# A change to a kernel

A Trainium2 kernel in raw Bass. Each change is traced through the code before it is run; then its result is given, and at the end why.

## The inputs

The reference program's inputs, by name, type and shape:

~~~text
x: float32 [64, 128, 512]
ctx_2048: float32 [64, 128, 512]
mask_BxS2_bk0: bool [64, 128]
L0_ffn_G: float32 [512, 8]
L0_ffn_gate_w: float32 [8, 64, 512]
L0_ffn_up_w: float32 [8, 64, 512]
L0_ffn_down_w: float32 [8, 512, 64]
L0_ffn_lora_A: float32 [8, 16, 512]
L0_ffn_lora_B: float32 [8, 512, 16]
~~~

## The kernel

This version passes the check below. Parts that the changes do not touch are left out, as marked.

~~~python
from contextlib import ExitStack
import numpy as np
import concourse.bass as bass
from concourse import mybir
F32 = mybir.dt.float32
BF16 = mybir.dt.bfloat16
I32 = mybir.dt.int32
U32 = mybir.dt.uint32
U8 = mybir.dt.uint8
ALU = mybir.AluOpType
ACT = mybir.ActivationFunctionType
AX = mybir.AxisListType
B, S, D = 64, 128, 512
P = 128
KD = D // P
E, FE, R = 8, 64, 16
TOK = B * S
EPS = 1e-5
BIG = 1e30
SCALE = 1.0 / np.sqrt(float(D))
TB = 4
NB = B // TB
REGION = TOK + 2 * P
NOWHERE = E // 2 * REGION
ROWS = NOWHERE + P
SKIP = 1 << 20
XW, MEAN, RSTD, W1, ROW1, W2, ROW2, TOKEN = 520, 512, 513, 514, 515, 516, 517, 518
ZW, H_AT, META = 1028, D, 2 * D
NMETA = 4
NQ = TOK // P + E - 1
GU = 2 * FE + R
KG = FE + R
WE = KD * GU + D
SWEEP = B + 11
TICKS = 2 * (NQ + 2)
RX, RC, RE = 11, 5, 16
RI, RO = 8, 8
IDENT, BEFORE, BASE, SIGN, BLOCK0, STEP, IOTA, UPTO, PART, IDS = 0, 128, 256, 264, 272, 280, 288, 296, 360, 361
NCONST = IDS + TB
def xattn_moe(nc, x, cc, mask, wd, g, consts, out):
    with ExitStack() as stack:
        def sb_of(held, name, shape, dt=F32):
            return held.enter_context(nc.sbuf_tensor(name, [P] + shape, dt))
        def sb(name, shape, dt=F32):
            return sb_of(stack, name, shape, dt)
        def sem(name):
            return stack.enter_context(nc.semaphore(name))
        def bank(name):
            return stack.enter_context(nc.psum_tensor(name, [P, 512], F32))
        banks = [bank(f"bank{i}") for i in range(8)]
        xT_ps, sc_ps, pT_ps, h2T_ps = banks[0], banks[1], banks[2], banks[5]
        rd_ps, rt_ps = banks[3:5], banks[6:8]
# ... lines 53 to 55 left out
        g_sb = sb("g_sb", [KD, E])
        const_sb = sb("const_sb", [NCONST])
        ident = const_sb[:, IDENT:IDENT + P]
        before, ones = sb("before", [P], BF16), sb("ones", [P], BF16)
        nhalf, nhalf4 = sb("nhalf", [1]), sb("nhalf4", [TB])
        pad = sb("pad", [ZW])
        t1 = sb("t1", [2, KG])
        counts, blocks = sb("counts", [2, E], I32), sb("blocks", [2, E], I32)
        ends2, ends, past = sb("ends2", [2, E, E]), sb("ends", [2, E]), sb("past", [2, E])
# ... lines 65 to 67 left out
        table_i, fill_i = sb("table_i", [4, P], I32), sb("fill_i", [2 * E], I32)
        with ExitStack() as sweep:
            x_sb = sb_of(sweep, "x_sb", [RX, D])
            cc_sb = sb_of(sweep, "cc_sb", [RC, 2, D])
            mask_sb = sb_of(sweep, "mask_sb", [B, S], U8)
            bias, valid, offset = sb_of(sweep, "bias", [TB, S]), sb_of(sweep, "valid", [B]), sb_of(sweep, "offset", [TB])
            st1, mv1, var1, rstd1 = sb_of(sweep, "st1", [2, 6]), sb_of(sweep, "mv1", [2, TB, 2]), sb_of(sweep, "var1", [TB]), sb_of(sweep, "rstd1", [2, TB])
            xn, xnT = sb_of(sweep, "xn", [2, D]), sb_of(sweep, "xnT", [2, KD, P])
            masked, rowmin = sb_of(sweep, "masked", [2, S]), sb_of(sweep, "rowmin", [2, 1])
            prob, rowsum, rinv = sb_of(sweep, "prob", [2, S]), sb_of(sweep, "rowsum", [2, 1]), sb_of(sweep, "rinv", [2, 1])
            pT = sb_of(sweep, "pT", [2, S])
# ... lines 79 to 88 left out
        x1_rows = nc.dram_tensor("x1_rows", (ROWS, XW), F32).ap()
        z_rows = nc.dram_tensor("z_rows", (ROWS, ZW), F32).ap()
        out_rows = out.rearrange("b s d -> (b s) d")
        x_loaded = [sem(f"x_loaded{i}") for i in range(RX)]
        cc_loaded = [sem(f"cc_loaded{i}") for i in range(RC)]
        const_loaded, g_loaded, wd_loaded = map(sem, ("const_loaded", "g_loaded", "wd_loaded"))
        mask_loaded = [sem(f"mask_loaded{i}") for i in range(4)]
        set_up, pad_set, before_ready = sem("set_up"), sem("pad_set"), sem("before_ready")
        st1_done, mv1_ready, rstd1_step, xn_ready = map(sem, ("st1_done", "mv1_ready", "rstd1_step", "xn_ready"))
        xT_done, xnT_ready, scores_done = map(sem, ("xT_done", "xnT_ready", "scores_done"))
        valid_ready, offset_ready, bias_ready = sem("valid_ready"), sem("offset_ready"), sem("bias_ready")
        masked_ready, prob_ready, rinv_ready = map(sem, ("masked_ready", "prob_ready", "rinv_ready"))
        pT_done, pT_ready, readout_done, x1_ready = map(sem, ("pT_done", "pT_ready", "readout_done", "x1_ready"))
        st2_done, mv2_ready, rstd2_step, h2_ready = map(sem, ("st2_done", "mv2_ready", "rstd2_step", "h2_ready"))
        h2T_done, h2T_ready, logits_done = map(sem, ("h2T_done", "h2T_ready", "logits_done"))
        top_ready, which_ready, gap_ready, lexp_ready, hot_ready = map(sem, ("top_ready", "which_ready", "gap_ready", "lexp_ready", "hot_ready"))
        lsum_ready, linv_ready, count_done, place_step, row_ready, seen_ready = map(
            sem, ("lsum_ready", "linv_ready", "count_done", "place_step", "row_ready", "seen_ready"))
        x1_scattered = [sem(f"x1_scattered{i}") for i in range(RE // TB)]
        total_done, tab_step, table_ready, tabT_done, tabT_ready, fill_ready = map(
            sem, ("total_done", "tab_step", "table_ready", "tabT_done", "tabT_ready", "fill_ready"))
        padded1, padded2 = sem("padded1"), sem("padded2")
# ... lines 111 to 114 left out
                  "y_done", "meta_ready", "z_ready"))
        def stored_before(q, s):
            return 16 * len(range(s, q, RO))
        def in_sweep(t, stage):
            return 0 <= t - stage < B
        def in_tick(t, stage):
            k, q = divmod(t - stage, NQ + 2)
            return k * NQ + q if 0 <= k < 2 and q < NQ else None
        block = stack.enter_context(nc.Block())
        @block.sync
        def _(sp):
            def load_x(n):
                if n >= RX:
                    sp.wait_ge(x1_ready, n - RX + 1)
                sp.dma_start(x_sb[:, n % RX, :], x[n]).then_inc(x_loaded[n % RX], 16)
            def load_cc(n):
                if n >= RC:
                    sp.wait_ge(readout_done, n - RC + 1)
                sp.dma_start(cc_sb[:, n % RC, :, :], cc[n]).then_inc(cc_loaded[n % RC], 16)
            for n in range(4):
                load_x(n)
            sp.dma_start(const_sb[:], consts).then_inc(const_loaded, 16)
            quarter = B // 4
            for m in range(4):
                tiles = slice(m * quarter, (m + 1) * quarter)
                sp.dma_start(mask_sb[:, tiles, :], mask[tiles].partition_broadcast(P)).then_inc(mask_loaded[m], 16)
                if m == 0:
                    load_cc(0)
                    load_x(4)
                    load_cc(1)
                    load_x(5)
            load_cc(2)
            load_x(6)
            sp.dma_start(g_sb[:], g).then_inc(g_loaded, 16)
            for n in range(3, 5):
                load_cc(n)
                load_x(2 * n + 1)
                load_x(2 * n + 2)
            for n in range(5, B):
                if n + 6 < B:
                    load_x(n + 6)
                load_cc(n)
                if n % 4 == 0 and n // 4 - 2 in range(E):
                    e = n // 4 - 2
                    sp.dma_start(wd_sb[:, e, :], wd[:, e, :]).then_inc(wd_loaded, 16)
            def fill(rows, width, k, filled):
                for e in range(E):
                    at = sp.value_load(fill_i[0:1, k * E + e:k * E + e + 1], min_val=0, max_val=NOWHERE - P)
                    sp.dma_start(rows[bass.ds(at, P), :], pad[:, 0:width]).then_inc(filled, 16)
                sp.dma_start(rows[NOWHERE:NOWHERE + P, :], pad[:, 0:width]).then_inc(filled, 16)
            def load_block(q, rows, width):
                k, at = divmod(q, NQ)
                first = sp.value_load(table_i[0:1, 2 + k, at:at + 1], min_val=0, max_val=NOWHERE)
                if q >= RI:
                    sp.wait_ge(z_ready, q - RI + 1)
                sp.dma_start(bi[:, q % RI, 0:width], rows[bass.ds(first, P), :]).then_inc(block_loaded[q % RI], 16)
            sp.wait_ge(pad_set, 2)
            sp.wait_ge(fill_ready, 1)
            fill(x1_rows, XW, 0, padded1)
            sp.wait_ge(tabT_ready, 1)
            for i in range(RE // TB):
                sp.wait_ge(x1_scattered[i], 16 * RE * (B // RE) // (RE // TB))
            sp.wait_ge(padded1, 16 * (E + 1))
            for q in range(NQ):
                load_block(q, x1_rows, XW)
                if q == RI:
                    fill(z_rows, ZW, 1, padded2)
            sp.wait_ge(padded2, 16 * (E + 1))
            for s in range(RO):
                sp.wait_ge(block_stored[s], stored_before(NQ, s))
            for q in range(NQ, 2 * NQ):
                load_block(q, z_rows, ZW)
# ... lines 187 to 189 left out
        def _(pe):
            def turn_x(n):
                pe.wait_ge(xn_ready, n + 1)
                if n >= 1:
                    pe.wait_ge(xnT_ready, n)
                for k in range(KD):
                    mm = pe.transpose(xT_ps[:, k * P:(k + 1) * P], xn[:, n % 2, k * P:(k + 1) * P], ident)
                mm.then_inc(xT_done, 1)
            def scores(n):
                pe.wait_ge(xnT_ready, n + 1)
                pe.wait_ge(cc_loaded[n % RC], 16 * (n // RC + 1))
                if n >= 1:
                    pe.wait_ge(masked_ready, n)
                for k in range(KD):
                    mm = pe.matmul(sc_ps[:, 0:S], xnT[:, n % 2, k, :], cc_sb[:, n % RC, 1, k * S:(k + 1) * S], start=(k == 0), stop=(k == KD - 1))
                mm.then_inc(scores_done, 1)
            def turn_prob(n):
                pe.wait_ge(prob_ready, n + 1)
                if n >= 1:
                    pe.wait_ge(pT_ready, n)
                pe.transpose(pT_ps[:, 0:S], prob[:, n % 2, :], ident).then_inc(pT_done, 1)
            def readout(n):
                pe.wait_ge(pT_ready, n + 1)
                if n >= 2:
                    pe.wait_ge(x1_ready, n - 1)
                pe.matmul(rd_ps[n % 2][:], pT[:, n % 2, :], cc_sb[:, n % RC, 0, :], start=True, stop=True).then_inc(readout_done, 1)
            def turn_h2(n):
                pe.wait_ge(h2_ready, n + 1)
                if n >= 1:
                    pe.wait_ge(h2T_ready, n)
                for k in range(KD):
                    mm = pe.transpose(h2T_ps[:, k * P:(k + 1) * P], h2[:, n % 2, k * P:(k + 1) * P], ident)
                mm.then_inc(h2T_done, 1)
            def logits(n):
                m, b = divmod(n, TB)
                pe.wait_ge(h2T_ready, n + 1)
                if n == 0:
                    pe.wait_ge(g_loaded, 16)
                if b == 0 and m >= 2:
                    pe.wait_ge(place_step, 3 * (m - 2) + 1)
                for k in range(KD):
                    mm = pe.matmul(rt_ps[m % 2][:, b * E:(b + 1) * E], h2T[:, n % 2, k, :], g_sb[:, k, :], start=(k == 0), stop=(k == KD - 1))
                mm.then_inc(logits_done, 1)
            def rank(m):
                i, width = m % 2, 2 * E
                counted = rt_ps[i][:, 64:64 + TB * width]
                pe.wait_ge(hot_ready, m + 1)
                pe.wait_ge(seen_ready, m + 1)
                if m == 0:
                    pe.wait_ge(before_ready, 1)
                chosen = hot[:, i, 0:TB, :].rearrange("p b f -> p (b f)")
                pe.matmul(counted, before[:], chosen, start=True, stop=False)
                for back in range(1, TB):
                    pe.matmul(counted[:, back * width:], ones[:], chosen[:, 0:(TB - back) * width], start=False, stop=False)
                pe.matmul(counted, ones[:], hot[:, i, TB:TB + 1, :].broadcast_to([P, TB, width]), start=False, stop=True).then_inc(count_done, 1)
            pe.wait_ge(const_loaded, 16)
            for t in range(SWEEP):
                if in_sweep(t, 1):
                    scores(t - 1)
                if in_sweep(t, 2):
                    turn_prob(t - 2)
                if in_sweep(t, 5):
                    logits(t - 5)
                if in_sweep(t, 10) and (t - 10) % TB == 0:
                    rank((t - 10) // TB)
                if in_sweep(t, 2):
                    readout(t - 2)
                if in_sweep(t, 0):
                    turn_x(t)
                if in_sweep(t, 4):
                    turn_h2(t - 4)
            pe.wait_ge(seen_ready, NB + 1)
            pe.matmul(rt_ps[NB % 2][:, 0:2 * E], ones[:], hot[:, NB % 2, TB, :], start=True, stop=True).then_inc(total_done, 1)
            pe.wait_ge(table_ready, 1)
            for k in range(4):
# ... lines 265 to 278 left out
            def expert_at(q):
                k, at = divmod(q, NQ)
                return pe.value_load(table_i[0:1, k, at:at + 1], min_val=0, max_val=(E - 1) * WE)
# ... lines 282 to 314 left out
        def _(act):
            def keep_xT(n):
                act.wait_ge(xT_done, n + 1)
                if n >= 2:
                    act.wait_ge(scores_done, n - 1)
                act.copy(xnT[:, n % 2, :, :], xT_ps[:].rearrange("p (k s) -> p k s", k=KD)).then_inc(xnT_ready, 1)
            def keep_pT(n):
                act.wait_ge(pT_done, n + 1)
                if n >= 2:
                    act.wait_ge(readout_done, n - 1)
                act.activation(pT[:, n % 2, :], pT_ps[:, 0:S], ACT.Copy, scale=valid[:, n:n + 1]).then_inc(pT_ready, 1)
            def keep_h2T(n):
                act.wait_ge(h2T_done, n + 1)
                if n >= 2:
                    act.wait_ge(logits_done, n - 1)
                act.copy(h2T[:, n % 2, :, :], h2T_ps[:].rearrange("p (k s) -> p k s", k=KD)).then_inc(h2T_ready, 1)
            def normalise_x1(n):
                act.wait_ge(rstd2_step, 3 * n + 3)
                if n >= 2:
                    act.wait_ge(h2T_done, n - 1)
                act.activation(h2[:, n % 2, :], xe[:, n % RE, 0:D], ACT.Identity, scale=xe[:, n % RE, RSTD:RSTD + 1],
                               bias=shift2[:, n % 2, :]).then_inc(h2_ready, 1)
            def mask_bias(m):
                act.wait_ge(offset_ready, m + 1)
                if m >= 1:
                    act.wait_ge(masked_ready, TB * m)
                for b in range(TB):
                    copy = act.activation(bias[:, b, :], mask_sb[:, TB * m + b, :], ACT.Identity, scale=BIG, bias=offset[:, b:b + 1])
                copy.then_inc(bias_ready, 1)
            def softmax_exp(n):
                act.wait_ge(masked_ready, n + 1)
                if n >= 2:
                    act.wait_ge(pT_done, n - 1)
                    act.wait_ge(rinv_ready, n - 1)
                act.activation(prob[:, n % 2, :], masked[:, n % 2, :], ACT.Exp, scale=-1.0, bias=rowmin[:, n % 2, :],
                               accum_out=rowsum[:, n % 2, :]).then_inc(prob_ready, 1)
            def router_exp(m):
                act.wait_ge(gap_ready, m + 1)
                act.activation(lexp[:], lexp[:], ACT.Exp).then_inc(lexp_ready, 1)
            act.wait_ge(const_loaded, 16)
            act.copy(before[:], const_sb[:, BEFORE:BEFORE + P]).then_inc(before_ready, 1)
            for t in range(SWEEP):
                if in_sweep(t, 2):
                    keep_pT(t - 2)
                if in_sweep(t, 0) and t % TB == 0:
                    mask_bias(t // TB)
                if in_sweep(t, 1):
                    softmax_exp(t - 1)
                if in_sweep(t, 9) and (t - 9) % TB == 0:
                    router_exp((t - 9) // TB)
                if in_sweep(t, 3):
                    normalise_x1(t - 3)
                if in_sweep(t, 0):
                    keep_xT(t)
                if in_sweep(t, 4):
                    keep_h2T(t - 4)
            act.wait_ge(tabT_done, 1)
            act.copy(table_i[0:1, :, :], rt_ps[1][0:1, :].rearrange("p (k q) -> p k q", k=4)).then_inc(tabT_ready, 1)
            def keep_hT(q):
                act.wait_ge(hT_done, q + 1)
                if q >= 2:
                    act.wait_ge(gu_done, q - 1)
                act.copy(hT[:, q % 2, :, :], hT_ps[q % 2][:].rearrange("p (k s) -> p k s", k=KD)).then_inc(hT_ready, 1)
            def half_tanh(q):
                act.wait_ge(gu_done, q + 1)
# ... lines 380 to 396 left out
        def _(dve):
            def stats_x(n):
                m, b = divmod(n, TB)
                dve.wait_ge(x_loaded[n % RX], 16 * (n // RX + 1))
                if n >= 2:
                    dve.wait_ge(mv1_ready, n - 1)
                dve.bn_stats(st1[:, n % 2, :], x_sb[:, n % RX, :]).then_inc(st1_done, 1)
                if m >= 2:
                    dve.wait_ge(xn_ready, n - 2 * TB + 1)
                dve.wait_ge(st1_done, n + 1)
                dve.bn_aggr(mv1[:, m % 2, b, :], st1[:, n % 2, :]).then_inc(mv1_ready, 1)
            def any_valid(m):
                tiles = slice(TB * m, TB * m + TB)
                if m % (NB // 4) == 0:
                    dve.wait_ge(mask_loaded[m // (NB // 4)], 16)
                dve.tensor_reduce(valid[:, tiles], mask_sb[:, tiles, :], AX.X, ALU.max).then_inc(valid_ready, 1)
                dve.wait_ge(valid_ready, m + 1)
                if m >= 1:
                    dve.wait_ge(bias_ready, m)
                dve.tensor_scalar(offset[:], valid[:, tiles], -BIG, None, ALU.mult).then_inc(offset_ready, 1)
            def normalise_x(n):
                m, b = divmod(n, TB)
                dve.wait_ge(rstd1_step, 2 * m + 2)
                if n >= 2:
                    dve.wait_ge(xT_done, n - 1)
                dve.tensor_scalar(xn[:, n % 2, :], x_sb[:, n % RX, :], mv1[:, m % 2, b, 0:1], rstd1[:, m % 2, b:b + 1],
                                  ALU.subtract, ALU.mult).then_inc(xn_ready, 1)
            def mask_scores(n):
                dve.wait_ge(scores_done, n + 1)
                dve.wait_ge(bias_ready, n // TB + 1)
                if n >= 2:
                    dve.wait_ge(prob_ready, n - 1)
                dve.tensor_tensor_reduce(masked[:, n % 2, :], sc_ps[:, 0:S], bias[:, n % TB, :], -SCALE, 3e38, ALU.add, ALU.min,
                                         rowmin[:, n % 2, :]).then_inc(masked_ready, 1)
            def row_weights(n):
                dve.wait_ge(prob_ready, n + 1)
                if n >= 2:
                    dve.wait_ge(x1_ready, n - 1)
                dve.reciprocal(rinv[:, n % 2, :], rowsum[:, n % 2, :]).then_inc(rinv_ready, 1)
            def add_readout(n):
                m, b = divmod(n, TB)
                dve.wait_ge(rinv_ready, n + 1)
                dve.wait_ge(readout_done, n + 1)
                if n >= RE and b == 0:
                    slots = RE // TB
                    dve.wait_ge(x1_scattered[m % slots], 16 * TB * (m // slots))
                dve.scalar_tensor_tensor(out=xe[:, n % RE, 0:D], in0=rd_ps[n % 2][:], scalar=rinv[:, n % 2, :], in1=x_sb[:, n % RX, :],
                                         op0=ALU.mult, op1=ALU.add).then_inc(x1_ready, 1)
# ... lines 445 to 451 left out
            def slots_of(m):
                at = TB * m % RE
                return slice(at, at + TB)
# ... lines 455 to 468 left out
            def choose(m):
                dve.wait_ge(which_ready, m + 1)
                dve.tensor_tensor(hot[:, m % 2, 0:TB, :].rearrange("p b (k e) -> p b k e", k=2),
                                  which[:, :, 0:2].rearrange("p b (k o) -> p b k o", o=1).broadcast_to([P, TB, 2, E]),
                                  const_sb[:, IOTA:IOTA + E].rearrange("p (b k e) -> p b k e", b=1, k=1).broadcast_to([P, TB, 2, E]),
                                  ALU.is_equal).then_inc(hot_ready, 1)
                dve.tensor_tensor(lexp[:], top[:], top[:, :, 0:1].broadcast_to([P, TB, E]), ALU.subtract).then_inc(gap_ready, 1)
            def seen(m):
                dve.wait_ge(hot_ready, m + 1)
                with nc.allow_low_precision(reason="counts of at most B tokens are exact in bf16"):
                    dve.tensor_reduce(hot[:, 1 - m % 2, TB, :], hot[:, m % 2, :, :].rearrange("p b f -> p f b"), AX.X, ALU.add).then_inc(seen_ready, 1)
            def weigh(m):
                dve.wait_ge(lexp_ready, m + 1)
                dve.tensor_reduce(lsum[:], lexp[:], AX.X, ALU.add).then_inc(lsum_ready, 1)
                dve.wait_ge(lsum_ready, m + 1)
                dve.reciprocal(linv[:], lsum[:]).then_inc(linv_ready, 1)
                dve.wait_ge(linv_ready, m + 1)
                dve.scalar_tensor_tensor(out=xe[:, slots_of(m), W1:W2 + 1:2], in0=lexp[:, :, 0:2], scalar=0.5,
                                         in1=linv[:].rearrange("p (b o) -> p b o", o=1).broadcast_to([P, TB, 2]),
                                         op0=ALU.mult, op1=ALU.mult)
            def locate(m):
                ps = rt_ps[m % 2][:, 64:64 + 2 * E * TB].rearrange("p (b k e) -> p (b k) e", b=TB, k=2)
                base = const_sb[:, BASE:BASE + E].rearrange("p (b e) -> p b e", b=1).broadcast_to([P, 2 * TB, E])
                sign = const_sb[:, SIGN:SIGN + E].rearrange("p (b e) -> p b e", b=1).broadcast_to([P, 2 * TB, E])
                spots = place[:].rearrange("p b k e -> p (b k) e")
                dve.wait_ge(count_done, m + 1)
                if m >= 1:
                    dve.wait_ge(row_ready, m)
                dve.tensor_tensor(spots, ps, sign, ALU.mult).then_inc(place_step, 1)
                dve.wait_ge(place_step, 3 * m + 1)
                dve.tensor_tensor(spots, spots, base, ALU.add).then_inc(place_step, 1)
                dve.wait_ge(place_step, 3 * m + 2)
                dve.tensor_tensor(place[:], place[:], hot[:, m % 2, 0:TB, :].rearrange("p b (k e) -> p b k e", k=2), ALU.mult).then_inc(place_step, 1)
                dve.tensor_scalar(xe[:, slots_of(m), TOKEN].bitcast(I32), const_sb[:, IDS:IDS + TB], float(TB * P * m), None, ALU.add)
                dve.wait_ge(place_step, 3 * m + 3)
                with nc.allow_low_precision(reason="one row number and zeros, exact in float32"):
                    dve.tensor_reduce(xe[:, slots_of(m), ROW1:ROW2 + 1:2].bitcast(I32), place[:], AX.X, ALU.add).then_inc(row_ready, 1)
            dve.memset(hot[:, 0, TB, :], 0.0).then_inc(seen_ready, 1)
            for n in range(5):
                stats_x(n)
                if n == 3:
                    dve.wait_ge(const_loaded, 16)
                    any_valid(0)
                    normalise_x(0)
            for t in range(SWEEP):
                if in_sweep(t, -5):
                    stats_x(t + 5)
                if in_sweep(t, 1):
                    mask_scores(t - 1)
                if in_sweep(t, -1):
                    normalise_x(t + 1)
                if in_sweep(t, 9) and (t - 9) % TB == 0:
                    pick((t - 9) // TB)
                    choose((t - 9) // TB)
                    seen((t - 9) // TB)
                if in_sweep(t, 10) and (t - 10) % TB == 0:
                    weigh((t - 10) // TB)
                    locate((t - 10) // TB)
                if t % TB == 2 and t // TB + 1 < NB:
                    any_valid(t // TB + 1)
                if in_sweep(t, 2):
                    row_weights(t - 2)
                    add_readout(t - 2)
                    stats_x1(t - 2)
            def of_expert(at):
                return const_sb[:, at:at + E].rearrange("p (k e) -> p k e", k=1).broadcast_to([P, 2, E])
            total = rt_ps[NB % 2][:, 0:2 * E].rearrange("p (k e) -> p k e", k=2)
# ... lines 536 to 569 left out
            def normalise(q):
                i, o = q % RI, q % RO
                dve.wait_ge(block_loaded[i], 16 * (q // RI + 1))
                if q >= RO:
                    dve.wait_ge(block_stored[o], stored_before(q, o))
                dve.tensor_scalar(bo[:, o, H_AT:H_AT + D], bi[:, i, 0:D], bi[:, i, MEAN:MEAN + 1], bi[:, i, RSTD:RSTD + 1],
                                  ALU.subtract, ALU.mult).then_inc(h_ready, 1)
# ... lines 577 to 606 left out
                    normalise(t + 2)
        @block.gpsimd
        def _(pool):
            def rstd_x(m):
                pool.wait_ge(mv1_ready, TB * m + TB)
                if m >= 1:
                    pool.wait_ge(rstd1_step, 2 * m)
                pool.tensor_scalar(var1[:], mv1[:, m % 2, :, 1], EPS, None, ALU.add).then_inc(rstd1_step, 1)
                pool.wait_ge(rstd1_step, 2 * m + 1)
                if m >= 2:
                    pool.wait_ge(xn_ready, TB * (m - 1))
                pool.tensor_tensor(rstd1[:, m % 2, :], var1[:], nhalf4[:], ALU.pow).then_inc(rstd1_step, 1)
            def rstd_x1(n):
                at = xe[:, n % RE, RSTD:RSTD + 1]
                pool.wait_ge(mv2_ready, n + 1)
                if n >= 2:
                    pool.wait_ge(rstd2_step, 3 * (n - 1))
                pool.tensor_scalar(var2[:, n % 2, :], at, EPS, None, ALU.add).then_inc(rstd2_step, 1)
                pool.wait_ge(rstd2_step, 3 * n + 1)
                pool.tensor_tensor(at, var2[:, n % 2, :], nhalf[:], ALU.pow).then_inc(rstd2_step, 1)
                pool.wait_ge(rstd2_step, 3 * n + 2)
                if n >= 2:
                    pool.wait_ge(h2_ready, n - 1)
                pool.tensor_scalar(shift2[:, n % 2, :], xe[:, n % RE, MEAN:MEAN + 1], at, -1.0, ALU.mult, ALU.mult).then_inc(rstd2_step, 1)
            def scatter_x1(n):
                m = n // TB
                pool.wait_ge(row_ready, m + 1)
                pool.indirect_dma_start(
                    out=x1_rows[:, :], out_offset=bass.IndirectOffsetOnAxis(ap=xe[:, n % RE, ROW1:ROW1 + 1].bitcast(I32), axis=0),
                    in_=xe[:, n % RE, :], in_offset=None, bounds_check=ROWS - 1, oob_is_err=False).then_inc(x1_scattered[m % (RE // TB)], 16)
            def scatter_block(q, rows, nrows, width, at):
                o = q % RO
                pool.wait_ge(z_ready, q + 1)
                pool.wait_ge(meta_ready, q + 1)
                pool.indirect_dma_start(
                    out=rows, out_offset=bass.IndirectOffsetOnAxis(ap=bo[:, o, META + at:META + at + 1].bitcast(I32), axis=0),
                    in_=bo[:, o, 0:width], in_offset=None, bounds_check=nrows - 1, oob_is_err=False).then_inc(block_stored[o], 16)
            pool.memset(nhalf[:], -0.5)
            pool.memset(nhalf4[:], -0.5).then_inc(set_up, 1)
            pool.memset(xe[:, :, TOKEN + 1:XW], 0.0)
            pool.memset(ones[:], 1.0).then_inc(set_up, 1)
            pool.memset(pad[:], 0.0).then_inc(pad_set, 1)
            pool.wait_ge(set_up, 2)
            rstd_x(0)
            pool.wait_ge(pad_set, 1)
            pool.memset(pad[:, ROW2:ROW2 + 1].bitcast(I32), SKIP)
            pool.memset(pad[:, META + 1:META + 3].bitcast(I32), SKIP).then_inc(pad_set, 1)
            for t in range(SWEEP + 4):
                if t % TB == 2 and t // TB + 1 < NB:
                    rstd_x(t // TB + 1)
                if in_sweep(t, 2):
                    rstd_x1(t - 2)
                if in_sweep(t, 11):
                    scatter_x1(t - 11)
            for q in range(2 * NQ):
                if q < NQ:
                    scatter_block(q, z_rows[:, :], ROWS, ZW, 1)
                else:
                    scatter_block(q, out_rows, TOK, D, 2)
def kernel(x, ctx_2048, mask_BxS2_bk0, L0_ffn_G, L0_ffn_gate_w, L0_ffn_up_w, L0_ffn_down_w, L0_ffn_lora_A, L0_ffn_lora_B):
# ... lines 667 to 669 left out
    mask = np.asarray(mask_BxS2_bk0)
# ... lines 671 to 677 left out
    consts = np.zeros((P, NCONST), np.float32)
# ... lines 679 to 692 left out
    args = [nc.dram_tensor(n, a.shape, mybir.dt.from_np(a.dtype), kind="ExternalInput").ap() for n, a in arrays.items()]
    args.append(nc.dram_tensor("out_x", (B, S, D), F32, kind="ExternalOutput").ap())
# ... lines 695 to 697 left out
~~~

## The check

Each version is built for the chip and then run in the instruction-level simulator with its race detector on. The run must end, and the outputs must be finite and agree with the reference within bounds. A version can fail by a data race, a semaphore race, a deadlock, NaN or inf, wrong values, a read of memory that it has not written, or a refusal by the build. The simulator fills memory that was never written with NaN and refuses most reads of bytes that still belong to an earlier tile. The race detector takes semaphore waits and drains, with what follows from them, as order. Queue order serves between TensorE's matmuls and transposes, except in the row-tile case below; on another engine it does not order a compute instruction's write after an earlier compute instruction's read, whatever the distance. It also counts as data races, when nothing orders them, two engines on one PSUM bank and 32-partition quadrant, reads included; two matmuls from different row tiles of one tiling mode into one bank and quadrant; and two Pool instructions in which different Q7 cores both read or both write the same 16 partitions, the cores being counted from each operand's start partition. A wait on an engine's compute instruction covers its earlier compute instructions. Most reads of SBUF or PSUM bytes last written under another tensor's name are refused, padding included.

## Change 1, to the kernel above

~~~diff
--- before.py
+++ after.py
@@ -27,6 +27,7 @@
 XW, MEAN, RSTD, W1, ROW1, W2, ROW2, TOKEN = 520, 512, 513, 514, 515, 516, 517, 518
 ZW, H_AT, META = 1028, D, 2 * D
 NMETA = 4
+NPAD = 8
 NQ = TOK // P + E - 1
 GU = 2 * FE + R
 KG = FE + R
@@ -56,9 +57,9 @@
         g_sb = sb("g_sb", [KD, E])
         const_sb = sb("const_sb", [NCONST])
         ident = const_sb[:, IDENT:IDENT + P]
-        before, ones = sb("before", [P], BF16), sb("ones", [P], BF16)
+        before, ones, tile_of = sb("before", [P], BF16), sb("ones", [P], BF16), sb("tile_of", [B], BF16)
         nhalf, nhalf4 = sb("nhalf", [1]), sb("nhalf4", [TB])
-        pad = sb("pad", [ZW])
+        pad, zeros = sb("pad", [NPAD]), sb("zeros", [S])
         t1 = sb("t1", [2, KG])
         counts, blocks = sb("counts", [2, E], I32), sb("blocks", [2, E], I32)
         ends2, ends, past = sb("ends2", [2, E, E]), sb("ends", [2, E]), sb("past", [2, E])
@@ -69,9 +70,10 @@
         with ExitStack() as sweep:
             x_sb = sb_of(sweep, "x_sb", [RX, D])
             cc_sb = sb_of(sweep, "cc_sb", [RC, 2, D])
-            mask_sb = sb_of(sweep, "mask_sb", [B, S], U8)
-            bias, valid, offset = sb_of(sweep, "bias", [TB, S]), sb_of(sweep, "valid", [B]), sb_of(sweep, "offset", [TB])
+            mask_sb, any_sb = sb_of(sweep, "mask_sb", [S], U8), sb_of(sweep, "any_sb", [1])
+            bias, valid = sb_of(sweep, "bias", [S], BF16), sb_of(sweep, "valid", [B])
             st1, mv1, var1, rstd1 = sb_of(sweep, "st1", [2, 6]), sb_of(sweep, "mv1", [2, TB, 2]), sb_of(sweep, "var1", [TB]), sb_of(sweep, "rstd1", [2, TB])
+            neg1, shift1 = sb_of(sweep, "neg1", [TB]), sb_of(sweep, "shift1", [2, TB])
             xn, xnT = sb_of(sweep, "xn", [2, D]), sb_of(sweep, "xnT", [2, KD, P])
             masked, rowmin = sb_of(sweep, "masked", [2, S]), sb_of(sweep, "rowmin", [2, 1])
             prob, rowsum, rinv = sb_of(sweep, "prob", [2, S]), sb_of(sweep, "rowsum", [2, 1]), sb_of(sweep, "rinv", [2, 1])
@@ -92,18 +94,18 @@
         x_loaded = [sem(f"x_loaded{i}") for i in range(RX)]
         cc_loaded = [sem(f"cc_loaded{i}") for i in range(RC)]
         const_loaded, g_loaded, wd_loaded = map(sem, ("const_loaded", "g_loaded", "wd_loaded"))
-        mask_loaded = [sem(f"mask_loaded{i}") for i in range(4)]
+        mask_loaded = sem("mask_loaded")
         set_up, pad_set, before_ready = sem("set_up"), sem("pad_set"), sem("before_ready")
         st1_done, mv1_ready, rstd1_step, xn_ready = map(sem, ("st1_done", "mv1_ready", "rstd1_step", "xn_ready"))
         xT_done, xnT_ready, scores_done = map(sem, ("xT_done", "xnT_ready", "scores_done"))
-        valid_ready, offset_ready, bias_ready = sem("valid_ready"), sem("offset_ready"), sem("bias_ready")
+        any_ready, valid_done, valid_ready, bias_ready = map(sem, ("any_ready", "valid_done", "valid_ready", "bias_ready"))
         masked_ready, prob_ready, rinv_ready = map(sem, ("masked_ready", "prob_ready", "rinv_ready"))
         pT_done, pT_ready, readout_done, x1_ready = map(sem, ("pT_done", "pT_ready", "readout_done", "x1_ready"))
         st2_done, mv2_ready, rstd2_step, h2_ready = map(sem, ("st2_done", "mv2_ready", "rstd2_step", "h2_ready"))
         h2T_done, h2T_ready, logits_done = map(sem, ("h2T_done", "h2T_ready", "logits_done"))
         top_ready, which_ready, gap_ready, lexp_ready, hot_ready = map(sem, ("top_ready", "which_ready", "gap_ready", "lexp_ready", "hot_ready"))
-        lsum_ready, linv_ready, count_done, place_step, row_ready, seen_ready = map(
-            sem, ("lsum_ready", "linv_ready", "count_done", "place_step", "row_ready", "seen_ready"))
+        lsum_ready, linv_ready, count_done, signed_ready, place_step, row_ready, seen_ready, token_ready = map(
+            sem, ("lsum_ready", "linv_ready", "count_done", "signed_ready", "place_step", "row_ready", "seen_ready", "token_ready"))
         x1_scattered = [sem(f"x1_scattered{i}") for i in range(RE // TB)]
         total_done, tab_step, table_ready, tabT_done, tabT_ready, fill_ready = map(
             sem, ("total_done", "tab_step", "table_ready", "tabT_done", "tabT_ready", "fill_ready"))
@@ -115,6 +117,9 @@
                   "y_done", "meta_ready", "z_ready"))
         def stored_before(q, s):
             return 16 * len(range(s, q, RO))
+        norm_groups = [(0, 1), (1, TB)] + [(n, n + TB) for n in range(TB, B, TB)]
+        def norms_done(n):
+            return 4 * next(i + 1 for i, (lo, hi) in enumerate(norm_groups) if n < hi)
         def in_sweep(t, stage):
             return 0 <= t - stage < B
         def in_tick(t, stage):
@@ -131,25 +136,22 @@
                 if n >= RC:
                     sp.wait_ge(readout_done, n - RC + 1)
                 sp.dma_start(cc_sb[:, n % RC, :, :], cc[n]).then_inc(cc_loaded[n % RC], 16)
-            for n in range(4):
-                load_x(n)
-            sp.dma_start(const_sb[:], consts).then_inc(const_loaded, 16)
-            quarter = B // 4
-            for m in range(4):
-                tiles = slice(m * quarter, (m + 1) * quarter)
-                sp.dma_start(mask_sb[:, tiles, :], mask[tiles].partition_broadcast(P)).then_inc(mask_loaded[m], 16)
-                if m == 0:
-                    load_cc(0)
-                    load_x(4)
-                    load_cc(1)
-                    load_x(5)
+            load_x(0)
+            load_x(1)
+            load_x(2)
+            load_cc(0)
+            load_x(3)
+            load_x(4)
+            load_cc(1)
+            load_x(5)
             load_cc(2)
             load_x(6)
-            sp.dma_start(g_sb[:], g).then_inc(g_loaded, 16)
-            for n in range(3, 5):
-                load_cc(n)
-                load_x(2 * n + 1)
-                load_x(2 * n + 2)
+            load_cc(3)
+            load_x(7)
+            load_x(8)
+            load_cc(4)
+            load_x(9)
+            load_x(10)
             for n in range(5, B):
                 if n + 6 < B:
                     load_x(n + 6)
@@ -157,20 +159,17 @@
                 if n % 4 == 0 and n // 4 - 2 in range(E):
                     e = n // 4 - 2
                     sp.dma_start(wd_sb[:, e, :], wd[:, e, :]).then_inc(wd_loaded, 16)
-            def fill(rows, width, k, filled):
+            def pad_z():
                 for e in range(E):
-                    at = sp.value_load(fill_i[0:1, k * E + e:k * E + e + 1], min_val=0, max_val=NOWHERE - P)
-                    sp.dma_start(rows[bass.ds(at, P), :], pad[:, 0:width]).then_inc(filled, 16)
-                sp.dma_start(rows[NOWHERE:NOWHERE + P, :], pad[:, 0:width]).then_inc(filled, 16)
+                    at = sp.value_load(fill_i[0:1, E + e:E + e + 1], min_val=0, max_val=NOWHERE - P)
+                    sp.dma_start(z_rows[bass.ds(at, P), META:ZW], pad[:, 0:ZW - META]).then_inc(padded2, 16)
+                sp.dma_start(z_rows[NOWHERE:NOWHERE + P, META:ZW], pad[:, 0:ZW - META]).then_inc(padded2, 16)
             def load_block(q, rows, width):
                 k, at = divmod(q, NQ)
                 first = sp.value_load(table_i[0:1, 2 + k, at:at + 1], min_val=0, max_val=NOWHERE)
                 if q >= RI:
                     sp.wait_ge(z_ready, q - RI + 1)
                 sp.dma_start(bi[:, q % RI, 0:width], rows[bass.ds(first, P), :]).then_inc(block_loaded[q % RI], 16)
-            sp.wait_ge(pad_set, 2)
-            sp.wait_ge(fill_ready, 1)
-            fill(x1_rows, XW, 0, padded1)
             sp.wait_ge(tabT_ready, 1)
             for i in range(RE // TB):
                 sp.wait_ge(x1_scattered[i], 16 * RE * (B // RE) // (RE // TB))
@@ -178,7 +177,7 @@
             for q in range(NQ):
                 load_block(q, x1_rows, XW)
                 if q == RI:
-                    fill(z_rows, ZW, 1, padded2)
+                    pad_z()
             sp.wait_ge(padded2, 16 * (E + 1))
             for s in range(RO):
                 sp.wait_ge(block_stored[s], stored_before(NQ, s))
@@ -200,8 +199,11 @@
                 pe.wait_ge(cc_loaded[n % RC], 16 * (n // RC + 1))
                 if n >= 1:
                     pe.wait_ge(masked_ready, n)
+                else:
+                    pe.wait_ge(bias_ready, 1)
+                pe.matmul(sc_ps[:, 0:S], tile_of[0:B, n:n + 1].broadcast_to([B, S]), bias[0:B, :], start=True, stop=False)
                 for k in range(KD):
-                    mm = pe.matmul(sc_ps[:, 0:S], xnT[:, n % 2, k, :], cc_sb[:, n % RC, 1, k * S:(k + 1) * S], start=(k == 0), stop=(k == KD - 1))
+                    mm = pe.matmul(sc_ps[:, 0:S], xnT[:, n % 2, k, :], cc_sb[:, n % RC, 1, k * S:(k + 1) * S], start=False, stop=(k == KD - 1))
                 mm.then_inc(scores_done, 1)
             def turn_prob(n):
                 pe.wait_ge(prob_ready, n + 1)
@@ -225,8 +227,9 @@
                 pe.wait_ge(h2T_ready, n + 1)
                 if n == 0:
                     pe.wait_ge(g_loaded, 16)
+                    pe.wait_ge(valid_ready, 1)
                 if b == 0 and m >= 2:
-                    pe.wait_ge(place_step, 3 * (m - 2) + 1)
+                    pe.wait_ge(signed_ready, m - 1)
                 for k in range(KD):
                     mm = pe.matmul(rt_ps[m % 2][:, b * E:(b + 1) * E], h2T[:, n % 2, k, :], g_sb[:, k, :], start=(k == 0), stop=(k == KD - 1))
                 mm.then_inc(logits_done, 1)
@@ -243,19 +246,21 @@
                     pe.matmul(counted[:, back * width:], ones[:], chosen[:, 0:(TB - back) * width], start=False, stop=False)
                 pe.matmul(counted, ones[:], hot[:, i, TB:TB + 1, :].broadcast_to([P, TB, width]), start=False, stop=True).then_inc(count_done, 1)
             pe.wait_ge(const_loaded, 16)
+            pe.wait_ge(any_ready, 1)
+            pe.matmul(rt_ps[0][:, 0:B], any_sb[0:B, :].broadcast_to([B, P]), ident[0:B, 0:B], start=True, stop=True).then_inc(valid_done, 1)
             for t in range(SWEEP):
                 if in_sweep(t, 1):
                     scores(t - 1)
                 if in_sweep(t, 2):
                     turn_prob(t - 2)
+                if in_sweep(t, 0):
+                    turn_x(t)
                 if in_sweep(t, 5):
                     logits(t - 5)
                 if in_sweep(t, 10) and (t - 10) % TB == 0:
                     rank((t - 10) // TB)
                 if in_sweep(t, 2):
                     readout(t - 2)
-                if in_sweep(t, 0):
-                    turn_x(t)
                 if in_sweep(t, 4):
                     turn_h2(t - 4)
             pe.wait_ge(seen_ready, NB + 1)
@@ -334,13 +339,13 @@
                     act.wait_ge(h2T_done, n - 1)
                 act.activation(h2[:, n % 2, :], xe[:, n % RE, 0:D], ACT.Identity, scale=xe[:, n % RE, RSTD:RSTD + 1],
                                bias=shift2[:, n % 2, :]).then_inc(h2_ready, 1)
-            def mask_bias(m):
-                act.wait_ge(offset_ready, m + 1)
-                if m >= 1:
-                    act.wait_ge(masked_ready, TB * m)
-                for b in range(TB):
-                    copy = act.activation(bias[:, b, :], mask_sb[:, TB * m + b, :], ACT.Identity, scale=BIG, bias=offset[:, b:b + 1])
-                copy.then_inc(bias_ready, 1)
+            def normalise_x(n):
+                m, b = divmod(n, TB)
+                act.wait_ge(rstd1_step, norms_done(n))
+                if n >= 2:
+                    act.wait_ge(xT_done, n - 1)
+                act.activation(xn[:, n % 2, :], x_sb[:, n % RX, :], ACT.Identity, scale=rstd1[:, m % 2, b:b + 1],
+                               bias=shift1[:, m % 2, b:b + 1]).then_inc(xn_ready, 1)
             def softmax_exp(n):
                 act.wait_ge(masked_ready, n + 1)
                 if n >= 2:
@@ -351,25 +356,40 @@
             def router_exp(m):
                 act.wait_ge(gap_ready, m + 1)
                 act.activation(lexp[:], lexp[:], ACT.Exp).then_inc(lexp_ready, 1)
+            act.dma_start(mask_sb[0:B, :], mask).then_inc(mask_loaded, 16)
+            act.dma_start(const_sb[:], consts).then_inc(const_loaded, 16)
+            act.dma_start(g_sb[:], g).then_inc(g_loaded, 16)
             act.wait_ge(const_loaded, 16)
+            act.copy(tile_of[:], ident[:, 0:B]).then_inc(before_ready, 1)
             act.copy(before[:], const_sb[:, BEFORE:BEFORE + P]).then_inc(before_ready, 1)
+            normalise_x(0)
+            act.wait_ge(valid_done, 1)
+            act.copy(valid[:], rt_ps[0][:, 0:B]).then_inc(valid_ready, 1)
             for t in range(SWEEP):
                 if in_sweep(t, 2):
                     keep_pT(t - 2)
-                if in_sweep(t, 0) and t % TB == 0:
-                    mask_bias(t // TB)
                 if in_sweep(t, 1):
                     softmax_exp(t - 1)
+                if in_sweep(t, 0):
+                    keep_xT(t)
                 if in_sweep(t, 9) and (t - 9) % TB == 0:
                     router_exp((t - 9) // TB)
                 if in_sweep(t, 3):
                     normalise_x1(t - 3)
-                if in_sweep(t, 0):
-                    keep_xT(t)
+                if in_sweep(t, -1):
+                    normalise_x(t + 1)
                 if in_sweep(t, 4):
                     keep_h2T(t - 4)
+            def pad_x1():
+                act.wait_ge(pad_set, 2)
+                act.wait_ge(fill_ready, 1)
+                for e in range(E):
+                    at = act.value_load(fill_i[0:1, e:e + 1], min_val=0, max_val=NOWHERE - P)
+                    act.dma_start(x1_rows[bass.ds(at, P), D:XW], pad[:, 0:XW - D]).then_inc(padded1, 16)
+                act.dma_start(x1_rows[NOWHERE:NOWHERE + P, D:XW], pad[:, 0:XW - D]).then_inc(padded1, 16)
             act.wait_ge(tabT_done, 1)
             act.copy(table_i[0:1, :, :], rt_ps[1][0:1, :].rearrange("p (k q) -> p k q", k=4)).then_inc(tabT_ready, 1)
+            pad_x1()
             def keep_hT(q):
                 act.wait_ge(hT_done, q + 1)
                 if q >= 2:
@@ -402,31 +422,19 @@
                     dve.wait_ge(mv1_ready, n - 1)
                 dve.bn_stats(st1[:, n % 2, :], x_sb[:, n % RX, :]).then_inc(st1_done, 1)
                 if m >= 2:
-                    dve.wait_ge(xn_ready, n - 2 * TB + 1)
+                    dve.wait_ge(rstd1_step, norms_done(n - 2 * TB))
                 dve.wait_ge(st1_done, n + 1)
                 dve.bn_aggr(mv1[:, m % 2, b, :], st1[:, n % 2, :]).then_inc(mv1_ready, 1)
-            def any_valid(m):
-                tiles = slice(TB * m, TB * m + TB)
-                if m % (NB // 4) == 0:
-                    dve.wait_ge(mask_loaded[m // (NB // 4)], 16)
-                dve.tensor_reduce(valid[:, tiles], mask_sb[:, tiles, :], AX.X, ALU.max).then_inc(valid_ready, 1)
-                dve.wait_ge(valid_ready, m + 1)
-                if m >= 1:
-                    dve.wait_ge(bias_ready, m)
-                dve.tensor_scalar(offset[:], valid[:, tiles], -BIG, None, ALU.mult).then_inc(offset_ready, 1)
-            def normalise_x(n):
-                m, b = divmod(n, TB)
-                dve.wait_ge(rstd1_step, 2 * m + 2)
-                if n >= 2:
-                    dve.wait_ge(xT_done, n - 1)
-                dve.tensor_scalar(xn[:, n % 2, :], x_sb[:, n % RX, :], mv1[:, m % 2, b, 0:1], rstd1[:, m % 2, b:b + 1],
-                                  ALU.subtract, ALU.mult).then_inc(xn_ready, 1)
+            def mask_rows():
+                dve.wait_ge(mask_loaded, 16)
+                dve.tensor_reduce(any_sb[0:B, :], mask_sb[0:B, :], AX.X, ALU.max).then_inc(any_ready, 1)
+                dve.wait_ge(any_ready, 1)
+                dve.tensor_scalar(bias[0:B, :], mask_sb[0:B, :], any_sb[0:B, :], BIG, ALU.subtract, ALU.mult).then_inc(bias_ready, 1)
             def mask_scores(n):
                 dve.wait_ge(scores_done, n + 1)
-                dve.wait_ge(bias_ready, n // TB + 1)
                 if n >= 2:
                     dve.wait_ge(prob_ready, n - 1)
-                dve.tensor_tensor_reduce(masked[:, n % 2, :], sc_ps[:, 0:S], bias[:, n % TB, :], -SCALE, 3e38, ALU.add, ALU.min,
+                dve.tensor_tensor_reduce(masked[:, n % 2, :], sc_ps[:, 0:S], zeros[:], -SCALE, 3e38, ALU.add, ALU.min,
                                          rowmin[:, n % 2, :]).then_inc(masked_ready, 1)
             def row_weights(n):
                 dve.wait_ge(prob_ready, n + 1)
@@ -488,44 +496,34 @@
                                          op0=ALU.mult, op1=ALU.mult)
             def locate(m):
                 ps = rt_ps[m % 2][:, 64:64 + 2 * E * TB].rearrange("p (b k e) -> p (b k) e", b=TB, k=2)
-                base = const_sb[:, BASE:BASE + E].rearrange("p (b e) -> p b e", b=1).broadcast_to([P, 2 * TB, E])
                 sign = const_sb[:, SIGN:SIGN + E].rearrange("p (b e) -> p b e", b=1).broadcast_to([P, 2 * TB, E])
-                spots = place[:].rearrange("p b k e -> p (b k) e")
                 dve.wait_ge(count_done, m + 1)
                 if m >= 1:
                     dve.wait_ge(row_ready, m)
-                dve.tensor_tensor(spots, ps, sign, ALU.mult).then_inc(place_step, 1)
-                dve.wait_ge(place_step, 3 * m + 1)
-                dve.tensor_tensor(spots, spots, base, ALU.add).then_inc(place_step, 1)
-                dve.wait_ge(place_step, 3 * m + 2)
-                dve.tensor_tensor(place[:], place[:], hot[:, m % 2, 0:TB, :].rearrange("p b (k e) -> p b k e", k=2), ALU.mult).then_inc(place_step, 1)
-                dve.tensor_scalar(xe[:, slots_of(m), TOKEN].bitcast(I32), const_sb[:, IDS:IDS + TB], float(TB * P * m), None, ALU.add)
-                dve.wait_ge(place_step, 3 * m + 3)
+                dve.tensor_tensor(place[:].rearrange("p b k e -> p (b k) e"), ps, sign, ALU.mult).then_inc(signed_ready, 1)
+            def find_rows(m):
+                dve.wait_ge(place_step, 2 * m + 2)
                 with nc.allow_low_precision(reason="one row number and zeros, exact in float32"):
                     dve.tensor_reduce(xe[:, slots_of(m), ROW1:ROW2 + 1:2].bitcast(I32), place[:], AX.X, ALU.add).then_inc(row_ready, 1)
             dve.memset(hot[:, 0, TB, :], 0.0).then_inc(seen_ready, 1)
-            for n in range(5):
+            dve.memset(zeros[:], 0.0)
+            stats_x(0)
+            mask_rows()
+            for n in range(1, 5):
                 stats_x(n)
-                if n == 3:
-                    dve.wait_ge(const_loaded, 16)
-                    any_valid(0)
-                    normalise_x(0)
             for t in range(SWEEP):
                 if in_sweep(t, -5):
                     stats_x(t + 5)
                 if in_sweep(t, 1):
                     mask_scores(t - 1)
-                if in_sweep(t, -1):
-                    normalise_x(t + 1)
                 if in_sweep(t, 9) and (t - 9) % TB == 0:
                     pick((t - 9) // TB)
                     choose((t - 9) // TB)
                     seen((t - 9) // TB)
                 if in_sweep(t, 10) and (t - 10) % TB == 0:
+                    locate((t - 10) // TB)
                     weigh((t - 10) // TB)
-                    locate((t - 10) // TB)
-                if t % TB == 2 and t // TB + 1 < NB:
-                    any_valid(t // TB + 1)
+                    find_rows((t - 10) // TB)
                 if in_sweep(t, 2):
                     row_weights(t - 2)
                     add_readout(t - 2)
@@ -607,15 +605,21 @@
                     normalise(t + 2)
         @block.gpsimd
         def _(pool):
-            def rstd_x(m):
-                pool.wait_ge(mv1_ready, TB * m + TB)
-                if m >= 1:
-                    pool.wait_ge(rstd1_step, 2 * m)
-                pool.tensor_scalar(var1[:], mv1[:, m % 2, :, 1], EPS, None, ALU.add).then_inc(rstd1_step, 1)
-                pool.wait_ge(rstd1_step, 2 * m + 1)
+            def norms_x(i):
+                lo, hi = norm_groups[i]
+                m, b = divmod(lo, TB)
+                own = slice(b, b + hi - lo)
+                pool.wait_ge(mv1_ready, hi)
+                if i >= 1:
+                    pool.wait_ge(rstd1_step, 4 * i)
+                pool.tensor_scalar(var1[:, own], mv1[:, m % 2, own, 1], EPS, None, ALU.add).then_inc(rstd1_step, 1)
+                pool.tensor_scalar(neg1[:, own], mv1[:, m % 2, own, 0], -1.0, None, ALU.mult).then_inc(rstd1_step, 1)
                 if m >= 2:
                     pool.wait_ge(xn_ready, TB * (m - 1))
-                pool.tensor_tensor(rstd1[:, m % 2, :], var1[:], nhalf4[:], ALU.pow).then_inc(rstd1_step, 1)
+                pool.wait_ge(rstd1_step, 4 * i + 2)
+                pool.tensor_tensor(rstd1[:, m % 2, own], var1[:, own], nhalf4[:, own], ALU.pow).then_inc(rstd1_step, 1)
+                pool.wait_ge(rstd1_step, 4 * i + 3)
+                pool.tensor_tensor(shift1[:, m % 2, own], neg1[:, own], rstd1[:, m % 2, own], ALU.mult).then_inc(rstd1_step, 1)
             def rstd_x1(n):
                 at = xe[:, n % RE, RSTD:RSTD + 1]
                 pool.wait_ge(mv2_ready, n + 1)
@@ -628,9 +632,19 @@
                 if n >= 2:
                     pool.wait_ge(h2_ready, n - 1)
                 pool.tensor_scalar(shift2[:, n % 2, :], xe[:, n % RE, MEAN:MEAN + 1], at, -1.0, ALU.mult, ALU.mult).then_inc(rstd2_step, 1)
+            def places(m):
+                base = const_sb[:, BASE:BASE + E].rearrange("p (b e) -> p b e", b=1).broadcast_to([P, 2 * TB, E])
+                spots = place[:].rearrange("p b k e -> p (b k) e")
+                at = TB * m % RE
+                pool.wait_ge(signed_ready, m + 1)
+                pool.tensor_tensor(spots, spots, base, ALU.add).then_inc(place_step, 1)
+                pool.wait_ge(place_step, 2 * m + 1)
+                pool.tensor_tensor(spots, spots, hot[:, m % 2, 0:TB, :].rearrange("p b (k e) -> p (b k) e", k=2), ALU.mult).then_inc(place_step, 1)
+                pool.tensor_scalar(xe[:, at:at + TB, TOKEN].bitcast(I32), const_sb[:, IDS:IDS + TB], float(TB * P * m), None, ALU.add).then_inc(token_ready, 1)
             def scatter_x1(n):
                 m = n // TB
                 pool.wait_ge(row_ready, m + 1)
+                pool.wait_ge(token_ready, m + 1)
                 pool.indirect_dma_start(
                     out=x1_rows[:, :], out_offset=bass.IndirectOffsetOnAxis(ap=xe[:, n % RE, ROW1:ROW1 + 1].bitcast(I32), axis=0),
                     in_=xe[:, n % RE, :], in_offset=None, bounds_check=ROWS - 1, oob_is_err=False).then_inc(x1_scattered[m % (RE // TB)], 16)
@@ -647,15 +661,18 @@
             pool.memset(ones[:], 1.0).then_inc(set_up, 1)
             pool.memset(pad[:], 0.0).then_inc(pad_set, 1)
             pool.wait_ge(set_up, 2)
-            rstd_x(0)
+            norms_x(0)
             pool.wait_ge(pad_set, 1)
-            pool.memset(pad[:, ROW2:ROW2 + 1].bitcast(I32), SKIP)
-            pool.memset(pad[:, META + 1:META + 3].bitcast(I32), SKIP).then_inc(pad_set, 1)
+            pool.memset(pad[:].bitcast(I32)[:, 1:3], SKIP)
+            pool.memset(pad[:].bitcast(I32)[:, ROW2 - D:ROW2 - D + 1], SKIP).then_inc(pad_set, 1)
+            norms_x(1)
             for t in range(SWEEP + 4):
                 if t % TB == 2 and t // TB + 1 < NB:
-                    rstd_x(t // TB + 1)
+                    norms_x(t // TB + 2)
                 if in_sweep(t, 2):
                     rstd_x1(t - 2)
+                if in_sweep(t, 10) and (t - 10) % TB == 0:
+                    places((t - 10) // TB)
                 if in_sweep(t, 11):
                     scatter_x1(t - 11)
             for q in range(2 * NQ):
~~~

### Trace

1. The diff in order.
- `NPAD = 8`; new `tile_of` (BF16 [P, 64]) and `zeros` [P, 128]; `pad` shrinks from 1028 to 8 columns.
- `mask_sb` becomes [P, S], used on 64 partitions; new `any_sb`, BF16 `bias`, `neg1`, `shift1`; `offset` goes.
- Semaphores: a single `mask_loaded`; `any_ready`, `valid_done`, `signed_ready`, `token_ready` are new; `place_step` now counts 2 per group; `norm_groups` and `norms_done` are new.
- SP: load order changes; `fill` becomes `pad_z`; x1 padding moves to ACT.
- PE: a bias matmul leads `scores`; a valid matmul goes into `rt_ps[0]`; `logits` waits on `signed_ready`; `turn_x` moves earlier.
- ACT: `normalise_x`, three DMAs, copies of `tile_of` and `valid`, `pad_x1`.
- DVE: `mask_rows`; `locate` is split, with `find_rows` last; `any_valid` and `normalise_x` leave.
- Pool: `norms_x`, `places`, and an extra wait in `scatter_x1`.

2. Bias arithmetic. The old value was `mask*BIG - valid*BIG`; the new one is `(mask - any)*BIG`, with batches on partitions 0 to 63. The stationary operand `tile_of[0:B, n:n+1].broadcast_to([B, S])` is one in row n and zero elsewhere, so every output row receives `bias[n, :]`. Zero times -1e30 stays zero and bf16 holds 1e30. The bias matmul has `start=True` and the four others `start=False`, in the same 128 columns of one bank. The Trainium skill page on PSUM says that the bits are set by the first matmul, so the rest add. Values agree.

3. Is `tile_of` written before PE reads it? PE never names `before_ready` for it, but `scores(n)` waits `xnT_ready >= n+1`, incremented by an ACT copy issued after the `tile_of` copy, and a wait on an engine's compute instruction covers its earlier compute instructions. `before_ready` now reaches 2 while `rank(0)` waits for 1; by then PE has waited on far later ACT work, so `before` is covered too. Both increments come from ACT in order.

4. `zeros` and `const_sb`. `dve.memset(zeros[:], 0.0)` has no increment, but `stats_x(0)` then waits `st1_done >= 1` on a later DVE instruction. The removed DVE `const_loaded` wait is replaced by `scores_done`, which follows PE's own `pe.wait_ge(const_loaded, 16)`. Pool reads `const_sb` behind `signed_ready`, hence behind the same wait.

5. `valid`. PE writes `rt_ps[0][:, 0:64]` after `const_loaded` and `any_ready`; ACT reads after `valid_done`; `logits(0)` waits `valid_ready >= 1` before touching that bank. No bank conflict there.

6. `norms_x` counts. The groups are (0,1), (1,4), (4,8) up to (60,64), 17 in all. For i = 0, `rstd1_step` goes 1, 2, 3, 4; `normalise_x(0)` waits for 4. For i = 1 the first wait is 4 and the end is 8. For tile 4, `norms_done(4)` = 12. At t = 2 Pool runs `norms_x(2)`, needing `mv1_ready >= 8`, supplied by `stats_x(7)` at DVE t = 2. At t = 58, i = 16 needs 64, supplied by `stats_x(63)`. Reuse of `mv1`: n = 8 waits for 4, n = 9 for 8, n = 12 for 12, each after Pool's reads. Reuse of `rstd1` and `shift1` waits `xn_ready >= TB*(m-1)`. All closed.

7. ACT reading `x_sb`: the Pool step it waits on follows `mv1_ready`, which follows `x_loaded`. Slot reuse waits `x1_ready`, which lies downstream of `xn_ready` through `xT`, `xnT`, scores, prob, pT and readout. Ordered.

8. Does moving `turn_x` on PE make a cycle? At t it needs `xn(t)`, from ACT's iteration t-1, which asks only for `xT_done >= t-1` and work of PE iterations up to t-1. ACT's `keep_xT(t)` asks for `turn_x(t)`, which PE reaches after `turn_prob(t-2)`, whose prob came at ACT t-1. None.

9. The split of `locate`. The first trip is t = 10, m = 0. DVE order at t = 10 is `stats_x(15)`, `mask_scores(9)`, `locate(0)`, `weigh(0)`, `find_rows(0)`, then `row_weights(8)`, `add_readout(8)`, `stats_x1(8)`. `locate(0)` needs `count_done >= 1`, given by `rank(0)` at PE t = 10, and increments `signed_ready` to 1. `find_rows(0)` executes `dve.wait_ge(place_step, 2 * m + 2)`, so it waits for 2. Only `places(0)` on Pool increments `place_step`.

10. When does Pool reach `places(0)`? Pool order at t = 10 is `norms_x(4)`, `rstd_x1(8)`, `places(0)`. `norms_x(4)` waits `mv1_ready >= 16`, met by `stats_x(15)` at the head of DVE t = 10, and `xn_ready >= 8`, met. Then `rstd_x1(8)` executes `pool.wait_ge(mv2_ready, n + 1)`, that is 9. The statistics of tile 8 come from `stats_x1(8)`, whose body is left out; the waiter's n + 1 and the unchanged call fix one increment per tile, and its input is `xe` from `add_readout(8)`.

11. Could `mv2_ready` reach 9 earlier? `stats_x1(7)` at t = 9 gives 8. `add_readout(8)` and `stats_x1(8)` are issued on DVE only after `find_rows(0)` in the same iteration. DVE waits for `place_step` 2, Pool waits for `mv2_ready` 9 before issuing the two instructions that would raise `place_step`. Each queue is blocked at its wait. The cycle is closed: `find_rows(0)` → `places(0)` → `rstd_x1(8)` → `stats_x1(8)` → `find_rows(0)`. The earlier version did all place steps on DVE, so no such edge existed.

12. Remaining place, briefly: padding rows in `x1_rows` now receive only columns D to XW, while `load_block` reads 0 to XW. Columns 0 to 511 of the padding rows appear unwritten, a possible refused read. It belongs to the phase after the sweep, which is never reached.

13. Weighing: the cycle of step 11 does not depend on timing and occurs at the first group, t = 10. Nothing earlier was found that races or reads unwritten bytes, and no new operand looks illegal. The forecast is a hang, ahead of the possible unwritten read of step 12.

Verdict before the run: it deadlocks (chance of passing: 3 in 100).

### Result

The version deadlocked.

~~~text
DeadlockException: Deadlock detected!
simulate(): machine quiescent with 6 timeline(s) still parked — deadlock:
  Core 0: DVE waits for PL, PL waits for DVE.
  Core 0: DVE is stuck at I-15378 (TensorReduce, kernel.py:507): place_step (Sem157) is 0 and must be >= 2. PL I-18581 (TensorTensor, kernel.py:640) would add 1, but comes 5 instructions after I-18573, where PL is stuck; 31 more instructions would add to it.
  Core 0: PL is stuck at I-18573 (EventSemaphore, just before kernel.py:628): mv2_ready (Sem142) is 8 and must be >= 9. DVE I-15389 (BNStatsAggregate, kernel.py:459) would add 1, but comes 7 instructions after I-15378, where DVE is stuck; 55 more instructions would add to it.
  Core 0: ACT is stuck at I-12683 (EventSemaphore, just before kernel.py:354): masked_ready (Sem134) is 10 and must be >= 11. DVE I-21434 (ISA, kernel.py:437) would add 1, but comes 14 instructions after I-15378, where DVE is stuck; 53 more instructions would add to it.
  Core 0: SP is stuck at I-103 (DMACopy, kernel.py:134): x1_ready (Sem140) is 8 and must be >= 9. DVE I-15384 (TensorScalarPtr, kernel.py:451) would add 1, but comes 4 instructions after I-15378, where DVE is stuck; 55 more instructions would add to it.
  Core 0: PE is stuck at I-2889 (EventSemaphore, just before kernel.py:204): xnT_ready (Sem128) is 11 and must be >= 12. ACT I-12687 (TensorCopy, kernel.py:325) would add 1, but comes 3 instructions after I-12683, where ACT is stuck; 52 more instructions would add to it.
~~~

## Trying a fix

Steps 9 to 11 found this fault. `place_step` 0 of 2 is `find_rows(0)`; `mv2_ready` 8 of 9 is `rstd_x1(8)`, issued on Pool ahead of `places(0)`. Issuing `places` first cuts that edge and leaves the split of `locate` intact.

~~~diff
--- before.py
+++ after.py
@@ -670,8 +670,8 @@
                 if t % TB == 2 and t // TB + 1 < NB:
                     norms_x(t // TB + 2)
+                if in_sweep(t, 10) and (t - 10) % TB == 0:
+                    places((t - 10) // TB)
                 if in_sweep(t, 2):
                     rstd_x1(t - 2)
-                if in_sweep(t, 10) and (t - 10) % TB == 0:
-                    places((t - 10) // TB)
                 if in_sweep(t, 11):
                     scatter_x1(t - 11)
~~~

`places(0)` now needs only `signed_ready` 1, from `locate(0)` after `rank(0)`; neither needs `rstd_x1(8)`, whose result `normalise_x1(8)` takes at t = 11. `norms_x(4)` needs statistics from the head of DVE's t = 10. The same holds every fourth t. The risk is the hidden one of step 12: columns 0 to 511 of padding rows in `x1_rows` are unwritten and may be refused or spread NaN. Chance of passing: 66 in 100.

The patched version produced NaN or inf.

~~~text
NonfiniteError: x1_rows has 53248 nan elements, 80%
~~~

### A second try, on top of the first

The run shows that the first fault is gone: the sweep now ends, and the fault that step 12 suspected shows. The message counts 53248 = 104 * 512 elements, and 128 * 520 * 0.8 = 53248: one `load_block` of `x1_rows` with 104 padding rows whose columns 0 to 511 are NaN. `pad_x1` writes `D:XW` only, while `load_block` reads `0:XW`. `pad_z` repeats the slip: it writes `META:ZW`, the read takes `0:ZW`, and rows marked `SKIP` likely get no scatter. A repair that keeps `load_block` loading whole blocks has to give every padding row finite data over the whole width read; a narrower load cannot tell padding rows from token rows. So `pad` regains `ZW` columns with its marks at their own offsets, while padding keeps its new queue and its one DMA per slot.

~~~diff
--- before.py
+++ after.py
@@ -28,5 +28,5 @@
 ZW, H_AT, META = 1028, D, 2 * D
 NMETA = 4
-NPAD = 8
+NPAD = ZW
 NQ = TOK // P + E - 1
 GU = 2 * FE + R
@@ -163,6 +163,6 @@
                 for e in range(E):
                     at = sp.value_load(fill_i[0:1, E + e:E + e + 1], min_val=0, max_val=NOWHERE - P)
-                    sp.dma_start(z_rows[bass.ds(at, P), META:ZW], pad[:, 0:ZW - META]).then_inc(padded2, 16)
-                sp.dma_start(z_rows[NOWHERE:NOWHERE + P, META:ZW], pad[:, 0:ZW - META]).then_inc(padded2, 16)
+                    sp.dma_start(z_rows[bass.ds(at, P), :], pad[:, 0:ZW]).then_inc(padded2, 16)
+                sp.dma_start(z_rows[NOWHERE:NOWHERE + P, :], pad[:, 0:ZW]).then_inc(padded2, 16)
             def load_block(q, rows, width):
                 k, at = divmod(q, NQ)
@@ -386,6 +386,6 @@
                 for e in range(E):
                     at = act.value_load(fill_i[0:1, e:e + 1], min_val=0, max_val=NOWHERE - P)
-                    act.dma_start(x1_rows[bass.ds(at, P), D:XW], pad[:, 0:XW - D]).then_inc(padded1, 16)
-                act.dma_start(x1_rows[NOWHERE:NOWHERE + P, D:XW], pad[:, 0:XW - D]).then_inc(padded1, 16)
+                    act.dma_start(x1_rows[bass.ds(at, P), :], pad[:, 0:XW]).then_inc(padded1, 16)
+                act.dma_start(x1_rows[NOWHERE:NOWHERE + P, :], pad[:, 0:XW]).then_inc(padded1, 16)
             act.wait_ge(tabT_done, 1)
             act.copy(table_i[0:1, :, :], rt_ps[1][0:1, :].rearrange("p (k q) -> p k q", k=4)).then_inc(tabT_ready, 1)
@@ -664,6 +664,6 @@
             norms_x(0)
             pool.wait_ge(pad_set, 1)
-            pool.memset(pad[:].bitcast(I32)[:, 1:3], SKIP)
-            pool.memset(pad[:].bitcast(I32)[:, ROW2 - D:ROW2 - D + 1], SKIP).then_inc(pad_set, 1)
+            pool.memset(pad[:, ROW2:ROW2 + 1].bitcast(I32), SKIP)
+            pool.memset(pad[:, META + 1:META + 3].bitcast(I32), SKIP).then_inc(pad_set, 1)
             norms_x(1)
             for t in range(SWEEP + 4):
~~~

Every padding row is now written over the full width that `load_block` reads, in both tables, with the rows and marks of the passing kernel. `padded1` and `padded2` still reach 16 * (E + 1). `pad` regains 4080 bytes per partition, which the passing kernel also held; `zeros` and `tile_of` add 640. The remaining risk is a fault in the later phases, not yet reached, or wrong values at the end. Chance of passing: 86 in 100.

The patched version passed the check.

The run confirms both repairs together (not run on a chip). The swap cures the deadlock without adding a wait; full-width padding cures the unwritten reads and gives up the narrow `pad`. "its new queue" holds only for `pad_x1`: `pad_z` stays on `sp`, as `fill` was. No run tested the `pad_z` hunk alone, and its cause leans on left-out lines for the scatter. By the printed lines, issuing `find_rows` after `stats_x1` would break the cycle too; that was not run.

## Why change 1 failed

The rule, from the code: each engine works through its own queue, so a wait cannot be met by an instruction queued behind it, directly or through another engine. Before the change DVE did every place step itself, so nothing on Pool stood between them.

The second fault has its own rule, from the check: a row that is loaded whole has to be written whole. Before the change `fill` wrote each padding row over the width that `load_block` reads later. The narrow `pad` kept the marks but left the data columns unwritten, in `x1_rows` and, by the lines of `pad_z`, in `z_rows`, which no run showed. A mark can keep a row's result out of a scatter; it does not keep the row out of a load.

A chip would hang on the first fault too: the debugging page of the Trainium skill gives an unsatisfiable set of semaphore waits as a cause of kernel hangs. The NaN of the second fault is the simulator's fill for unwritten memory; no run shows what a chip would read there.

The trace in hindsight. Steps 9 to 11 decided the first fault. Step 10 rested on the left-out body of `stats_x1`; the message's `mv2_ready` count settles it. Step 8 is false in saying `xn(t)` "asks only for `xT_done >= t-1`" and PE work: `normalise_x` on ACT also waits `rstd1_step >= norms_done(n)`, 8 for tile 1, supplied by Pool. That did not change its finding about PE.

Step 12 was right about `x1_rows`: once the deadlock was gone, the first try's run stopped on just those unwritten columns. It named only `x1_rows`, though `pad_z` had the same narrowing; the patched version widens both.

To carry over. When a change hands part of one engine's chain to another and back, write both queues for the first trip, and for a later one where further waits begin, and check that no wait the helper passes first is met only by work queued behind the caller's own wait. When a change narrows a write, compare it with the width of each later read.
